# Transformer block with conditioned layer norms, causal attention and a GELU MLP

A Trainium2 kernel in raw Bass, and a series of changes to it. Each change is traced through the code, then its result is given.

Five engine programs run in one block and are ordered by named semaphores alone. The first phase turns the condition into six modulation rows, normalises the first five row blocks and stores their query, key and value products in DRAM. An attention loop of 32 iterations with four heads each then forms scores, exponentials and value sums, while rows for later iterations, and later the W1 and projection weights, are prepared beside it. A final loop over 32 row blocks applies the projection, the second norm and the MLP. Most float32 operands are split into an F32R high part and an F32R low part, so that the query, key, value, projection and MLP products take three matmuls for each 128-row slice of the contraction.

## The inputs

The reference program's inputs, by name, type and shape:

~~~text
x: float32 [8, 1024, 512]
cond_1024: float32 [8, 512]
L0_cond_Wqkv: float32 [512, 1536]
L0_cond_Wproj: float32 [512, 512]
L0_cond_bproj: float32 [512]
L0_cond_W1: float32 [512, 2048]
L0_cond_b1: float32 [2048]
L0_cond_W2: float32 [2048, 512]
L0_cond_b2: float32 [512]
L0_cond_g1: float32 [512]
L0_cond_be1: float32 [512]
L0_cond_g2: float32 [512]
L0_cond_be2: float32 [512]
L0_cond_Wada: float32 [512, 3072]
L0_cond_bada: float32 [3072]
~~~

## The kernel

This version passes the check below. Parts that the changes do not touch are left out, as marked.

~~~python
from contextlib import ExitStack
import concourse.bass as bass
from concourse import mybir
ALU = mybir.AluOpType
ACT = mybir.ActivationFunctionType
AX_X = mybir.AxisListType.X
F32 = mybir.dt.float32
F32R = mybir.dt.float32r
BF16 = mybir.dt.bfloat16
P = 128
EPS = 1e-5
MASKED = -1e30
LOWEST = -3e38
GH = 4
RA = 256
AHEAD = 5
HALF = 512
NSTEP = 12
STEPS = GH * NSTEP
RING = 8
LAG = 5
LOW_LAG = 2
POOL_LOW_LAG = 1
POOL_LOW = (1, 5, 9)
OUT_LAG = 3
def score_chunks():
    out = []
    for half in range(2):
        for kt in range(4 * (half + 1)):
            q0 = max(HALF * half, P * kt)
            out.append((half, kt, q0, HALF * (half + 1) - q0))
    return out
def max_chunks():
    out = []
    for qt in range(8):
        for part in range(1 + qt // 4):
            k0 = HALF * part
            out.append((qt, part, k0, min(HALF, P * (qt + 1) - k0)))
    return out
CHUNKS = score_chunks()
MAXES = max_chunks()
NMAX = len(MAXES) + 1
assert len(CHUNKS) == NSTEP
MAX_AT = {7: [(2, 0), (2, 1)], 8: [(2, 2)], 9: [(2, 3)], 10: [(2, 4), (2, 5)], 11: [(2, 6)],
          0: [(1, 7)], 1: [(1, 8)], 2: [(1, 9)], 3: [(1, 10)], 4: [(1, 11)], 6: [(1, NMAX - 1)]}
NEARLY = 7
JOIN_AT = 5
LN_STATS_AT, LN_TURN_AT, LN_SPLIT_AT = 1, 5, 6
A_ITEMS = ["v0", "v1"] + [f"qk{m}" for m in range(8)]
A_AT = dict(zip([10, 14, 18, 22, 26, 30, 34, 38, 42, 46], A_ITEMS))
A_NTURN, A_NITEM = 2, len(A_ITEMS)
A_N = A_NTURN + A_NITEM
ATT_AT, ATT_SPLIT_AT, BASE_AT = 2, 3, 4
PROJECT_AT = (5, 6)
RESIDUAL_AT = (6, 7)
STATS_AT, RSTD_AT, NORM_AT, TURN_AT, REST_AT = 8, 9, 10, 11, 11
ROWS_HI_AT, ROWS_LO_AT = 12, 13
FINISH_AT = OUT_LAG - 1
PIECE_AT = {14: 0, 30: 1}
PIECE_LOW_AT = {17: (0, 0), 20: (0, 1), 33: (1, 0), 36: (1, 1)}
def low_place(c):
    mine = [k for k in range(NSTEP) if (k in POOL_LOW) == (c in POOL_LOW)]
    return ("prob_lo_pool" if c in POOL_LOW else "prob_lo"), len(mine), mine.index(c) + 1
def flat(i, s):
    j, c = divmod(s, NSTEP)
    return (i - 1, j + GH, c) if j < 0 else (i, j, c)
def wait(eng, sem, value):
    if isinstance(value, int) and value <= 0:
        return
    eng.wait_ge(sem, value)
def build(nc, x, cond, Wqkv, Wproj, bproj, W1, b1, W2, b2, g1, be1, g2, be2, Wada, bada, out):
    B, T, D = x.shape
    H, HD = 16, 32
    F = W1.shape[1]
    KT = D // P
    FT = F // P
    ROWS = B * T
    QK3 = 3 * D
    SCALE = float(HD) ** -0.5
    VW = 2 * HD + 1
    NIT = B * H // GH
    NA = ROWS // RA
    NR = RA // P
    IPB = H // GH
# ... lines 85 to 87 left out
    qk_dram = nc.dram_tensor("qk_split", (2, IPB, 2, P, ROWS), F32, kind="Internal").ap()
    v_dram = nc.dram_tensor("v_split", (ROWS, H, VW), F32, kind="Internal").ap()
    o_dram = nc.dram_tensor("attended", (H, VW, ROWS), F32, kind="Internal").ap()
    r_dram = nc.dram_tensor("inverse_sums", (H, ROWS), F32, kind="Internal").ap()
    mod_dram = nc.dram_tensor("modulation", (6, B, D), F32, kind="Internal").ap()
    with ExitStack() as keep:
        sems = {}
        def sem(name):
            if name not in sems:
                sems[name] = keep.enter_context(nc.semaphore(name))
            return sems[name]
        def sb(stack, name, shape, dt=F32):
            return stack.enter_context(nc.sbuf_tensor(name, shape, dt))
        def sb_full_low(stack, name, shape):
            with nc.sbuf_tensor(name + "_full", shape, F32) as full:
                pass
            return full, sb(stack, name + "_l", shape, F32R)
        def psum(stack, name, shape):
            return stack.enter_context(nc.psum_tensor(name, shape, F32))
# ... lines 107 to 132 left out
        with nc.sbuf_tensor("wada", [P, 6, KT, D], F32) as wada:
# ... lines 134 to 184 left out
        NQKL = 6 * 16
# ... lines 186 to 191 left out
        def w2_piece(t, n):
            return t[:, 2 * n:2 * n + 2, :]
        def past(eng, name):
            eng.sem_inc(sem(f"past_{name}"), 1)
        block = keep.enter_context(nc.Block())
        @block.sync
        def _(sp):
# ... lines 199 to 204 left out
            def load_x(ia):
                wait(sp, sem("xn_ready"), ia)
                sp.dma_start(xin[:], x_rows[bass.ds(ia * RA, RA)].rearrange("(r p) d -> p r d", p=P))\
                  .then_inc(sem("x_loaded"), 16)
            load_x(0)
            for n in range(6):
                sp.dma_start(wada[:, n], wa_v[:, :, n * D:(n + 1) * D]).then_inc(sem(f"wada_loaded{n}"), 16)
                if n == 1:
                    for k in range(KT):
                        sp.dma_start(wqkv[:, k], wq_v[:, k]).then_inc(sem(f"wqkv_loaded{k}"), 16)
            for half, (first, end) in enumerate(((0, 2), (2, 6))):
                sp.wait_ge(sem("mod_ready"), end)
# ... lines 217 to 222 left out
            def load_head(i, j):
# ... lines 224 to 234 left out
                for tile, kind, order in ((kst, 1, (0, 1, 0)), (qst, 0, (0, 0, 1))):
                    for s, hl in enumerate(order):
                        sp.dma_start(tile[HD * s:HD * (s + 1), j, :].bitcast(F32),
                                     qk_dram[kind, hg, hl, HD * j:HD * (j + 1), rows]
                                     if isinstance(i, int) else
                                     qk_dram[kind, bass.ds(hg, 1), hl, HD * j:HD * (j + 1), rows]
                                     .rearrange("a p r -> (a p) r"))\
                          .then_inc(qk_loaded[j], 16)
                wait(sp, sem("pv_done"), i * (GH * NSTEP) - (GH - 1 - j) * NSTEP
                     if not isinstance(i, int) or i > 0 else 0)
                src = v_dram[rows].rearrange("(k p) h c -> p k h c", p=P)
                if isinstance(i, int):
                    src = src[:, :, hg * GH + j]
                else:
                    src = src[:, :, bass.ds(hg * GH + j, 1)].rearrange("p k h c -> p k (h c)")
                sp.dma_start(vst[:, j].bitcast(F32), src).then_inc(v_loaded[j], 16)
            def place_max(i, j):
                wait(sp, sem("max_done"), (i * GH + j + 1) * NMAX)
                sp.dma_start(qst[96:97, j, :].bitcast(F32), m_row[:, j % 2, :].bitcast(F32)).then_inc(m_loaded[j], 16)
            for j in range(GH):
                load_head(0, j)
            place_max(0, 0)
            def turn(i, with_x):
                for j in range(GH):
                    place_max(i - 1 if j < 3 else i, (j + 1) % GH)
                    load_head(i, j)
                    if j == 2 and with_x:
                        load_x(i + AHEAD)
            def load_piece(i):
                n = (i - (NIT - AHEAD)) * 2
                sp.wait_ge(sem("a_formed"), NA * A_N)
                wait(sp, sem("w1p_hi"), n)
                for q in range(2):
                    if isinstance(i, int) and i == NIT - 1:
                        src = wp_v[:, 2 * q:2 * q + 2]
                        dst = wa[:, n + q].rearrange("p (k d) -> p k d", k=2)
                    else:
                        src = w1_v[:, bass.ds(i - (NIT - AHEAD), 1), q].rearrange("p k f -> p (k f)")
                        dst = wa[:, bass.ds(n + q, 1)].rearrange("p a f -> p (a f)")
                    sp.dma_start(dst, src).then_inc(sem(f"w1p_loaded{q}"), 16)
            with sp.Fori(1, NIT - AHEAD) as i:
                turn(i, True)
            turn(NIT - AHEAD, False)
            load_piece(NIT - AHEAD)
            with sp.Fori(NIT - AHEAD + 1, NIT - 1) as i:
                turn(i, False)
                load_piece(i)
            turn(NIT - 1, False)
            load_piece(NIT - 1)
            for j in range(1, GH):
                place_max(NIT - 1, j)
            for s in range(2):
                sp.wait_ge(o_stored[s], 16 * NIT * GH)
            seg = 8
            for h in range(H):
                sp.dma_start(x1[seg * h:seg * (h + 1), 0].rearrange("p r d -> p (r d)"),
                             o_dram[h, 2 * HD].rearrange("(s r) -> s r", s=seg)).then_inc(sem("sums_loaded"), 16)
            def load_attended(u, parts=(0, 1, 2)):
                rows = bass.ds(u * RA, RA)
                wait(sp, sem("att_ready"), u)
                o_v = o_dram.rearrange("(k j) c r -> j c k r", j=GH)
                r_v = r_dram.rearrange("(k j) r -> j k r", j=GH)
                for j in range(GH):
                    for part in parts:
                        src = o_v[j, HD * part:HD * (part + 1), :, rows] if part < 2 else \
                            r_v[j, :, rows].partition_broadcast(HD)
                        sp.dma_start(oin[HD * j:HD * (j + 1), part], src).then_inc(sem("o_loaded"), 16)
            def load_gate(dst, m, u, done):
                b = u // IPB
                src = mod_dram[m, b] if isinstance(u, int) else \
                    mod_dram[m, bass.ds(b, 1)].rearrange("a d -> (a d)")
                sp.dma_start(dst, src.partition_broadcast(P)).then_inc(done, 16)
            def load_x_gate(u):
                wait(sp, sem("x1_based"), u)
                load_gate(gate1[:], 2, u, sem("gate1_loaded"))
                for dst, src in ((bias1[:, 0], bproj), (bias2[:, 0], b2)):
                    sp.dma_start(dst, src.partition_broadcast(P)).then_inc(sem("gate1_loaded"), 16)
                wait(sp, sem("turned2"), 2 * u)
                sp.dma_start(xc[:], x_rows[bass.ds(u * RA, RA)].rearrange("(r p) d -> p r d", p=P))\
                  .then_inc(sem("xc_loaded"), 16)
            def load_gate2(u, par):
                wait(sp, sem("y_added"), 2 * (u - 1) if not isinstance(u, int) or u > 0 else 0)
                load_gate(gate2[:, par], 5, u, sem("gate2_loaded"))
            def store_rows(u, par):
                sp.wait_ge(sem("y_added"), 2 * u + 2)
                sp.dma_start(out_rows[bass.ds(u * RA, RA)].rearrange("(r p) d -> p r d", p=P), x1[:, par])\
                  .then_inc(sem(f"out_stored{par}"), 16)
            def during(u, par, stores, loads):
                if stores:
                    store_rows(u - 1, 1 - par)
                load_gate2(u + 1, 1 - par)
                if loads:
                    load_attended(u + 2)
                    load_x_gate(u + 2)
# ... lines 329 to 340 left out
            during(1, 1, True, True)
            with sp.Fori(1, NA // 2 - 1) as uu:
                for par in range(2):
                    during(uu * 2 + par, par, True, True)
            during(NA - 2, 0, True, False)
            store_rows(NA - 2, 0)
            store_rows(NA - 1, 1)
# ... lines 348 to 350 left out
        def _(pe):
            pe.wait_ge(sem("ident_ready"), 2)
            pe.wait_ge(sem("silu_ready"), 1)
            for k in range(KT):
                mm = pe.transpose(psA[:, 0, k * B:(k + 1) * B], csb[:, 3, k * P:(k + 1) * P], ident[0:B, 0:B])
            mm.then_inc(sem("cond_turned"), 1)
            pe.wait_ge(sem("cond_copied"), 1)
            def modulation(first, end):
                for n in range(first, end + 1):
                    if n < end:
                        pe.wait_ge(sem(f"wada_loaded{n}"), 16)
                        wait(pe, sem("mod_ready"), n - 1)
                        for k in range(KT):
                            mm = pe.matmul(psT[0:B, n % 2, :], sT[:, k, :], wada[:, n, k, :],
                                           start=(k == 0), stop=(k == KT - 1))
                        mm.then_inc(sem("mod_formed"), 1)
                    if n > first:
                        pe.wait_ge(sem("mod_ready"), n)
                        for k in range(KT):
                            c = ((n - 1) * KT + k) * B
                            mm = pe.transpose(psO[:, int(n > 2), c:c + B], mod[:, n - 1, k * P:(k + 1) * P], ident[0:B, 0:B])
                        mm.then_inc(sem("mod_turned"), 1)
            modulation(0, 2)
            def part_a_turn(ia):
                pe.wait_ge(sem("xn_ready"), ia + 1)
                for n in range(A_NTURN):
                    wait(pe, sem("a_lo_done"), ia * A_NITEM - 1 + n if not isinstance(ia, int) or ia > 0 else 0)
                    for k in range(2):
                        for r in range(NR):
                            mm = pe.transpose(psA[:, n, k * RA + r * P:k * RA + (r + 1) * P],
                                              xn[:, r, (2 * n + k) * P:(2 * n + k + 1) * P], ident[:])
                    mm.then_inc(sem("a_formed"), 1)
            def part_a(ia, name):
                idx = A_NTURN + A_ITEMS.index(name)
                if idx == A_NTURN:
                    pe.wait_ge(sem("xm_hi"), ia + 1)
# ... lines 387 to 392 left out
                for k in range(KT):
                    if name[0] == "v":
                        r = int(name[1:])
                        for a, w in ((xm_h, wqkv_h), (xm_h, wqkv_l), (xm_l, wqkv_h)):
                            mm = pe.matmul(psA[:, idx % 2, :], a[:, k, r * P:(r + 1) * P], w[:, k, 2 * D:3 * D],
                                           start=(n == 0), stop=(n == 3 * KT - 1))
                            n += 1
                    else:
                        m = int(name[2:])
                        for a, w in ((xm_h, wqkv_h), (xm_l, wqkv_h), (xm_h, wqkv_l)):
                            mm = pe.matmul(psA[:, idx % 2, 0:RA], w[:, k, m * P:(m + 1) * P], a[:, k, :],
                                           start=(n == 0), stop=(n == 3 * KT - 1))
                            n += 1
                mm.then_inc(sem("a_formed"), 1)
            def max_item(i, j, n):
                head = i * GH + j
# ... lines 409 to 412 left out
                if n == NMAX - 1:
                    pe.wait_ge(sem("max_joined"), head + 1)
                    pe.transpose(bank[0:8, 0:P], mxc[:], ident[:]).then_inc(sem("max_formed"), 1)
                    return
                qt, part, k0, w = MAXES[n]
# ... lines 418 to 420 left out
                if diag:
                    mm = pe.matmul(bank[:, w - P:w], ident_b[:], mask_q[:], start=False, stop=True,
                                   skip_group_check=True)
                mm.then_inc(sem("max_formed"), 1)
            def scores(i, j, c):
                n = i * (GH * NSTEP) + j * NSTEP + c
# ... lines 427 to 434 left out
                if diag:
                    mm = pe.matmul(bank[:, 0:P], ident_b[:], mask_k[:], start=False, stop=True,
                                   skip_group_check=True)
                mm.then_inc(sem("scores_ready"), 1)
            def values(i, j, c):
                n = i * (GH * NSTEP) + j * NSTEP + c
# ... lines 441 to 492 left out
            def project(u, par, r):
                pe.wait_ge(sem("att_lo"), u + 1)
                wait(pe, sem("y2_done"), 2 * (u - 1) + r + 1 if not isinstance(u, int) or u > 0 else 0)
                n = 0
                for k in range(KT):
                    for a, w in ((a_h, wp_h), (a_h, wp_l), (a_l, wp_h)):
                        mm = pe.matmul(psP[:, r, :], a[:, par, k, r * P:(r + 1) * P], w[:, k, :],
                                       start=(n == 0), stop=(n == 3 * KT - 1))
                        n += 1
                mm.then_inc(sem("projected"), 1)
            def turn2(u):
                pe.wait_ge(sem("xn2_ready"), u + 1)
                for n in range(2):
                    for k in range(2):
                        for r in range(NR):
                            mm = pe.transpose(psP[:, n, k * RA + r * P:k * RA + (r + 1) * P],
                                              xc[:, r, (2 * n + k) * P:(2 * n + k + 1) * P], ident[:])
                    mm.then_inc(sem("turned2"), 1)
            def hidden(u, par, m):
                if m == 0:
# ... lines 513 to 515 left out
                for k in range(KT):
                    for w, a in ((w1_h, a_h), (w1_h, a_l), (w1_l, a_h)):
                        mm = pe.matmul(psH[:, m % 4, 0:RA], w[:, k, m * P:(m + 1) * P], a[:, par, k, :],
                                       start=(n == 0), stop=(n == 3 * KT - 1))
                        n += 1
                mm.then_inc(sem("hidden_ready"), 1)
            def mlp_out(u, m):
                if isinstance(u, int) and u == 0 and m % 2 == 0:
                    pe.wait_ge(sem("w2_lo"), m // 2 + 1)
                pe.wait_ge(sem("h_lo"), u * FT + m + 1)
                for r in range(NR):
                    if m == 0:
                        wait(pe, sem("gated2"), 2 * u - 1 + r if not isinstance(u, int) or u > 0 else 0)
                    for n, (a, w) in enumerate(((h_h, w2_h), (h_h, w2_l), (h_l, w2_h))):
                        mm = pe.matmul(psY[:, r, :], a[:, m % 4, r * P:(r + 1) * P], w[:, m, :],
                                       start=(m == 0 and n == 0), stop=(m == FT - 1 and n == 2),
                                       skip_group_check=True)
                mm.then_inc(sem("mlp_done"), 1)
            def rows(u, par, prepare):
                for m in range(FT):
# ... lines 536 to 559 left out
        def _(act):
            act.wait_ge(sem("cond_loaded"), 16)
            act.activation(csb[:, 1], csb[:, 0], ACT.Exp, scale=-1.0).then_inc(sem("cond_exp"), 1)
            act.wait_ge(sem("cond_turned"), 1)
            act.activation(sT[:].rearrange("p k b -> p (k b)"), psA[:, 0, 0:KT * B], ACT.Copy)\
               .then_inc(sem("cond_copied"), 1)
            def a_modulate(ia):
                b = ia // IPB
                for n in range(A_NTURN):
                    act.wait_ge(sem("a_formed"), ia * A_N + n + 1)
                    for k in range(2):
                        kk = 2 * n + k
                        ca, cb = (coef[:, w, b, kk:kk + 1] if isinstance(ia, int) else
                                  coef[:, w, bass.ds(b, 1), kk] for w in (0, 1))
                        a = act.activation(xm[:, kk, :], psA[:, n, k * RA:(k + 1) * RA], ACT.Identity,
                                           scale=ca, bias=cb)
                    a.then_inc(sem("a_hi_done"), 1)
# ... lines 577 to 602 left out
            def part_a(ia, name):
                a_high(ia, name)
                at = A_ITEMS.index(name)
                if at:
                    a_store(ia, A_ITEMS[at - 1])
            def exps(i, j, c):
                n = i * (GH * NSTEP) + j * NSTEP + c
                slot = (j * NSTEP + c) % RING
                w = CHUNKS[c][3]
                wait(act, sem("pv_done"), n - RING + 1)
                act.wait_ge(sem("scores_ready"), n + 1)
                act.activation(e_full[:, slot, 0:w], psT[:, c % 2, 0:w], ACT.Exp, scale=SCALE)\
                   .then_inc(sem("exp_done"), 1)
            def o_copy(i, j, half):
                head = i * GH + j
                wait(act, o_stored[half], head * 16)
                act.wait_ge(sem("pv_done"), head * NSTEP + (4 if half == 0 else NSTEP))
                act.activation(o_sb[:, half, :], psO[0:VW, half, :], ACT.Copy).then_inc(sem("o_copied"), 1)
            def o_store(i, j, half):
                act.wait_ge(sem("o_copied"), (i * GH + j) * 2 + half + 1)
                b, hg = i // IPB, i % IPB
                cols = bass.ds(b * T + half * HALF, HALF)
                dst = o_dram[hg * GH + j, :, cols] if isinstance(i, int) else \
                    o_dram[bass.ds(hg * GH + j, 1), :, cols].rearrange("a c r -> (a c) r")
                act.dma_start(dst, o_sb[:, half, :]).then_inc(o_stored[half], 16)
            def outputs(i, s):
                for half, end in ((0, 4), (1, NSTEP)):
                    for lag, what in ((0, o_copy), (1, o_store)):
                        at = s - end - LAG - lag
                        if at % NSTEP == 0 and not (isinstance(i, int) and i == 0 and at < 0):
                            ii, j, _ = flat(i, at)
                            what(ii, j, half)
            def piece_high(i, q):
                n = (i - (NIT - AHEAD)) * 2 + q
                act.wait_ge(sem(f"w1p_loaded{q}"), (i - (NIT - AHEAD) + 1) * 16)
                act.activation(wa_h[:, bass.ds(n, 1)], wa[:, bass.ds(n, 1)], ACT.Copy)\
                   .then_inc(sem("w1p_hi"), 1)
            def iteration(i, with_a):
                for s in range(STEPS):
                    outputs(i, s)
                    exps(i, *divmod(s, NSTEP))
                    if with_a and s == LN_TURN_AT:
                        a_modulate(i + AHEAD)
                    if with_a and s in A_AT:
                        part_a(i + AHEAD, A_AT[s])
                    if not with_a and s in PIECE_AT:
                        piece_high(i, PIECE_AT[s])
                if with_a:
                    a_store(i + AHEAD, A_ITEMS[-1])
            def a_products(ia):
                for name in A_ITEMS:
                    part_a(ia, name)
                a_store(ia, A_ITEMS[-1])
            for k in range(KT):
                act.wait_ge(sem(f"wqkv_loaded{k}"), 16)
                act.activation(wqkv_h[:, k, :], wqkv[:, k, :], ACT.Copy).then_inc(sem("wqkv_hi"), 1)
            act.wait_ge(sem("coef_ready"), 1)
            a_modulate(0)
            a_products(0)
            a_modulate(1)
            with act.Fori(1, AHEAD - 1) as ia:
                a_products(ia)
                a_modulate(ia + 1)
            a_products(AHEAD - 1)
            iteration(0, True)
            with act.Fori(1, NIT - AHEAD) as i:
                iteration(i, True)
            with act.Fori(NIT - AHEAD, NIT) as i:
                iteration(i, False)
            for s in range(LAG + 2):
                outputs(NIT, s)
            for half in range(2):
                act.wait_ge(o_stored[half], 16 * NIT * GH)
            for n in range(W2_PIECES):
                act.dma_start(w2_piece(w2_full, n), w2_piece(w2_v, n)).then_inc(sem(f"w2_loaded{n}"), 16)
            def modulate2(u, par):
                b = u // IPB
                for n in range(2):
                    act.wait_ge(sem("turned2"), 2 * u + n + 1)
                    for k in range(2):
                        kk = 2 * n + k
                        ca, cb = (coef[:, w, b, kk:kk + 1] if isinstance(u, int) else
                                  coef[:, w, bass.ds(b, 1), kk] for w in (2, 3))
                        a = act.activation(a_full[:, par, kk, :], psP[:, n, k * RA:(k + 1) * RA],
                                           ACT.Identity, scale=ca, bias=cb)
                    a.then_inc(sem("y2_done"), 1)
            def gelu(u, m):
                wait(act, sem("mlp_done"), u * FT + m - 3)
                act.wait_ge(sem("hidden_ready"), u * FT + m + 1)
                act.activation(h_full[:, m % 4, :], psH[:, m % 4, 0:RA], ACT.Gelu, bias=b1c[:, m:m + 1])\
                   .then_inc(sem("gelu_done"), 1)
            def rows(u, par, prepare):
                for m in range(FT):
                    gelu(u, m)
                    if prepare and m == TURN_AT:
                        modulate2(u + 1, 1 - par)
            act.wait_ge(sem("small_loaded"), 5 * 16)
            modulate2(0, 0)
            for par in range(2):
                rows(par, par, True)
            with act.Fori(1, NA // 2 - 1) as uu:
                for par in range(2):
                    rows(uu * 2 + par, par, True)
            rows(NA - 2, 0, True)
            rows(NA - 1, 1, False)
        @block.vector
        def _(dve):
            dve.memset(mx[:], LOWEST).then_inc(sem("mx_set"), 1)
            dve.memset(kst[96:97].bitcast(F32), -1.0).then_inc(sem("kst_set"), 1)
            dve.wait_ge(sem("cond_exp"), 1)
            dve.tensor_scalar_add(csb[:, 1], csb[:, 1], 1.0).then_inc(sem("silu_step"), 1)
            dve.wait_ge(sem("silu_step"), 1)
            dve.reciprocal(csb[:, 2], csb[:, 1]).then_inc(sem("silu_step"), 1)
            dve.wait_ge(sem("silu_step"), 2)
            dve.tensor_tensor(csb[:, 3], csb[:, 0], csb[:, 2], ALU.mult).then_inc(sem("silu_ready"), 1)
            def wqkv_low(k):
                dve.wait_ge(sem("wqkv_hi"), k + 1)
                dve.tensor_tensor(wqkv_l[:, k, :], wqkv[:, k, :], wqkv_h[:, k, :].bitcast(F32),
                                  ALU.subtract).then_inc(sem("wqkv_lo"), 1)
            dve.wait_ge(sem("bada_loaded"), 16)
            def modulation(first, end):
                for n in range(first, end):
                    dve.wait_ge(sem("mod_formed"), n + 1)
                    dve.tensor_tensor(mod[:, n], psT[0:B, n % 2, :], bada_sb[:, n], ALU.add)\
                       .then_inc(sem("mod_ready"), 1)
            def coefficients(c, shift, scale):
                dve.wait_ge(sem("mod_turned"), 2 + 4 * c)
                turned = psO[:, c, 0:6 * KT * B].rearrange("p (n k b) -> p n k b", n=6, k=KT)
                for k in range(KT):
                    for w in range(2):
                        dve.tensor_scalar(coef[:, 2 * c + w, :, k], turned[:, scale, k, :], 1.0,
                                          gb[:, 2 * c + w, k:k + 1], ALU.add, ALU.mult).then_inc(sem("coef_step"), 1)
                dve.wait_ge(sem("coef_step"), 2 * KT * (c + 1))
                dve.tensor_tensor(coef[:, 2 * c + 1].rearrange("p b k -> p k b"),
                                  coef[:, 2 * c + 1].rearrange("p b k -> p k b"), turned[:, shift], ALU.add)\
                   .then_inc(sem("coef_ready"), 1)
            modulation(0, 2)
            dve.wait_ge(sem("small_loaded"), 5 * 16)
            coefficients(0, 0, 1)
            for k in range(KT):
                wqkv_low(k)
            def normalise(ia):
                dve.wait_ge(sem("x_loaded"), 16 * (ia + 1))
# ... lines 746 to 753 left out
                dve.wait_ge(sem("ln_rstd"), ia + 1)
                wait(dve, sem("a_formed"), ia * A_N - A_NITEM if not isinstance(ia, int) or ia > 0 else 0)
                for r in range(NR):
                    a = dve.tensor_scalar(xn[:, r], xin[:, r], aggr[:, r, 0:1], rstd[:, r:r + 1],
                                          ALU.subtract, ALU.mult)
                a.then_inc(sem("xn_ready"), 1)
            def a_split(ia):
                dve.wait_ge(sem("a_hi_done"), ia * A_N + A_NTURN)
                wait(dve, sem("a_formed"), ia * A_N)
                dve.tensor_copy(xm_h[:], xm[:]).then_inc(sem("xm_hi"), 1)
            def a_low(ia, name):
# ... lines 765 to 770 left out
                else:
                    m = int(name[2:])
                    src, hi, lo = psA[:, idx % 2, 0:RA], qk_h[:, m % 2, :], qk_l[:, m % 2, :]
                dve.tensor_tensor(lo, src, hi.bitcast(F32), ALU.subtract).then_inc(sem("a_lo_done"), 1)
            def max_item(i, j, n):
                head = i * GH + j
                if n == NMAX - 1:
                    slot = (j - 2) % GH
                    wait(dve, m_loaded[slot], (i + (j - 2) // GH + 1) * 16)
                    dve.wait_ge(sem("max_formed"), head * NMAX + n + 1)
                    dve.tensor_copy(m_row[:, j % 2, :], psS[0:8, (j + n) % 2, 0:P]).then_inc(sem("max_done"), 1)
                    return
                qt, part, _, w = MAXES[n]
                if n == 0:
                    wait(dve, sem("max_joined"), head)
                dve.wait_ge(sem("max_formed"), head * NMAX + n + 1)
                dve.tensor_reduce(mx[:, part, qt:qt + 1], psS[:, (j + n) % 2, 0:w], AX_X, ALU.max)\
                   .then_inc(sem("max_done"), 1)
            def max_join(i, j):
                head = i * GH + j
                dve.wait_ge(sem("max_done"), head * NMAX + NMAX - 1)
                wait(dve, sem("max_done"), head * NMAX)
                dve.tensor_tensor(mxc[:], mx[:, 0], mx[:, 1], ALU.max).then_inc(sem("max_joined"), 1)
            def prob_low(i, j, c):
                n = i * (GH * NSTEP) + j * NSTEP + c
                slot = (j * NSTEP + c) % RING
                w = CHUNKS[c][3]
                dve.wait_ge(sem("prob_hi"), n + 1)
                dve.tensor_tensor(e_l[:, slot, 0:w], e_full[:, slot, 0:w], e_h[:, slot, 0:w].bitcast(F32),
                                  ALU.subtract).then_inc(sem("prob_lo"), 1)
            def low_step(i, s):
                if isinstance(i, int) and i == 0 and s < LOW_LAG:
                    return
                at = flat(i, s - LOW_LAG)
                if at[2] not in POOL_LOW:
                    prob_low(*at)
            def iteration(i, with_a, last):
                for s in range(STEPS):
                    j, c = divmod(s, NSTEP)
                    for d, n in MAX_AT.get(c, ()):
                        if not (last and j + d >= GH):
                            max_item(i + (j + d) // GH, (j + d) % GH, n)
                    if c == JOIN_AT and not (last and j + 1 >= GH):
                        max_join(i + (j + 1) // GH, (j + 1) % GH)
                    if with_a and s == LN_STATS_AT:
                        normalise(i + AHEAD)
                    if with_a and s == LN_SPLIT_AT:
                        a_split(i + AHEAD)
                    low_step(i, s)
                    if with_a and s in A_AT:
                        a_low(i + AHEAD, A_AT[s])
            normalise(0)
# ... lines 823 to 840 left out
            for head, items in ((0, NMAX), (1, NEARLY)):
                for n in range(items):
                    if n == NMAX - 1:
                        max_join(0, head)
                    max_item(0, head, n)
            iteration(0, True, False)
            with dve.Fori(1, NIT - AHEAD) as i:
                iteration(i, True, False)
            with dve.Fori(NIT - AHEAD, NIT - 1) as i:
                iteration(i, False, False)
            iteration(NIT - 1, False, True)
            for s in range(LOW_LAG):
                low_step(NIT, s)
            dve.wait_ge(sem("sums_loaded"), 16 * H)
            dve.reciprocal(x1[:, 1], x1[:, 0]).then_inc(sem("sums_inverted"), 1)
            def attended(u, par):
                dve.wait_ge(sem("o_loaded"), 12 * 16 * (u + 1))
                dve.tensor_tensor(oin[:, 0], oin[:, 0], oin[:, 1], ALU.add).then_inc(sem("att_joined"), 1)
                dve.wait_ge(sem("att_joined"), u + 1)
                wait(dve, sem("hidden_ready"), (u - 1) * FT if not isinstance(u, int) or u > 1 else 0)
                dve.tensor_tensor(a_full[:, par], oin[:, 0], oin[:, 2], ALU.mult)\
                   .then_inc(sem("att_ready"), 1)
            def attended_split(u, par):
                dve.wait_ge(sem("att_ready"), u + 1)
                dve.tensor_copy(a_h[:, par], a_full[:, par]).then_inc(sem("att_hi"), 1)
                dve.wait_ge(sem("att_hi"), u + 1)
                dve.tensor_tensor(a_l[:, par], a_full[:, par], a_h[:, par].bitcast(F32), ALU.subtract)\
                   .then_inc(sem("att_lo"), 1)
            def base(u):
                dve.wait_ge(sem("gate1_loaded"), 48 * (u + 1))
                dve.tensor_tensor(bias1[:, 0], bias1[:, 0], gate1[:], ALU.mult).then_inc(sem("bias1_ready"), 1)
                dve.wait_ge(sem("bias1_ready"), u + 1)
                dve.wait_ge(sem("xc_loaded"), 16 * (u + 1))
                dve.tensor_tensor(xc[:], xc[:], bias1[:].to_broadcast([P, NR, D]), ALU.add)\
                   .then_inc(sem("xc_based"), 1)
            def residual(u, par, r):
                dve.wait_ge(sem("projected"), u * NR + r + 1)
                wait(dve, sem("y_added"), 2 * (u - 1) + r - 1)
                dve.tensor_tensor(tmp[:, r], psP[:, r], gate1[:], ALU.mult).then_inc(sem("gated"), 1)
                dve.wait_ge(sem("gated"), u * NR + r + 1)
                if r == 0:
                    dve.wait_ge(sem("xc_based"), u + 1)
                    wait(dve, sem(f"out_stored{par}"), (u // 2) * 16 if isinstance(u, int) else u * 8 - 8 * par)
                dve.tensor_tensor(x1[:, par, r], xc[:, r], tmp[:, r], ALU.add).then_inc(sem("x1_step"), 1)
            def statistics(u, par):
                for r in range(NR):
                    dve.wait_ge(sem("x1_step"), u * NR + r + 1)
                    dve.bn_stats(stats2[:, r], x1[:, par, r]).then_inc(sem("ln2_stats"), 1)
            def deviation(u):
                for r in range(NR):
                    dve.wait_ge(sem("ln2_stats"), u * NR + r + 1)
                    past(dve, "dve")
                    dve.bn_aggr(aggr2[:, r], stats2[:, r]).then_inc(sem("ln2_aggr"), 1)
                dve.wait_ge(sem("ln2_aggr"), u * NR + NR)
                dve.tensor_scalar_add(veps2[:], aggr2[:, :, 1], EPS).then_inc(sem("ln2_veps"), 1)
            def norm(u, par):
                dve.wait_ge(sem("ln2_rstd"), u + 1)
                for r in range(NR):
                    a = dve.tensor_scalar(xc[:, r], x1[:, par, r], aggr2[:, r, 0:1], rstd2[:, r:r + 1],
                                          ALU.subtract, ALU.mult)
                a.then_inc(sem("xn2_ready"), 1)
            def rest(u, par):
                dve.wait_ge(sem("gate2_loaded"), 16 * (u + 1))
                dve.tensor_tensor(bias2[:, 0], bias2[:, 0], gate2[:, par], ALU.mult).then_inc(sem("bias2_ready"), 1)
                dve.wait_ge(sem("bias2_ready"), u + 1)
                dve.wait_ge(sem("xn2_ready"), u + 1)
                dve.tensor_tensor(x1[:, par], x1[:, par], bias2[:].to_broadcast([P, NR, D]), ALU.add)\
                   .then_inc(sem("x1_based"), 1)
            def rows_high(u, par):
                dve.wait_ge(sem("y2_done"), 2 * u + 2)
                dve.tensor_copy(a_h[:, par], a_full[:, par]).then_inc(sem("rows_hi"), 1)
            def rows_low(u, par):
                dve.wait_ge(sem("rows_hi"), u + 1)
                dve.tensor_tensor(a_l[:, par], a_full[:, par], a_h[:, par].bitcast(F32), ALU.subtract)\
                   .then_inc(sem("rows_lo"), 1)
            def hidden_high(u, m):
                dve.wait_ge(sem("gelu_done"), u * FT + m + 1)
                dve.tensor_copy(h_h[:, m % 4, :], h_full[:, m % 4, :]).then_inc(sem("h_hi"), 1)
            def finish(u, par):
                dve.wait_ge(sem("mlp_done"), (u + 1) * FT)
                for r in range(NR):
                    wait(dve, sem("x1_step"), u * NR + r + 1)
                    dve.tensor_tensor(tmp[:, r], psY[:, r], gate2[:, par], ALU.mult).then_inc(sem("gated2"), 1)
                for r in range(NR):
                    dve.wait_ge(sem("gated2"), u * NR + r + 1)
                    if r == 0:
                        dve.wait_ge(sem("x1_based"), u + 1)
                    dve.tensor_tensor(x1[:, par, r], x1[:, par, r], tmp[:, r], ALU.add).then_inc(sem("y_added"), 1)
            def prepare_step(u, par, m):
# ... lines 930 to 949 left out
            def rows(u, par, prepare):
                for m in range(FT):
                    hidden_high(u, m)
                    if m == FINISH_AT and not (isinstance(u, int) and u == 0):
                        finish(u - 1, 1 - par)
                    if prepare:
                        prepare_step(u + 1, 1 - par, m)
# ... lines 957 to 967 left out
        def _(pool):
            pool.memset(ident[:], 0.0).then_inc(sem("pool_set"), 1)
            pool.memset(ident_b[:], 0.0).then_inc(sem("pool_set"), 1)
            pool.memset(mask_q[:], 0.0).then_inc(sem("pool_set"), 1)
# ... lines 972 to 984 left out
            def low(dst, full, high):
                return pool.tensor_tensor(dst, full, high.bitcast(F32), ALU.subtract)
            def a_rstd(ia):
                pool.wait_ge(sem("ln_veps"), ia + 1)
                pool.tensor_tensor(rstd[:], veps[:], power[:], ALU.pow).then_inc(sem("ln_rstd"), 1)
            def a_split(ia):
                pool.wait_ge(sem("xm_hi"), ia + 1)
                low(xm_l[:], xm[:], xm_h[:]).then_inc(sem("xm_lo"), 1)
            def prob_high(i, j, c):
                n = i * (GH * NSTEP) + j * NSTEP + c
                slot = (j * NSTEP + c) % RING
                w = CHUNKS[c][3]
                pool.wait_ge(sem("exp_done"), n + 1)
                past(pool, "pool")
                pool.tensor_scalar(e_h[:, slot, 0:w], e_full[:, slot, 0:w], 1.0, 1.0, ALU.mult, ALU.mult)\
                    .then_inc(sem("prob_hi"), 1)
            def low_step(i, s):
                if isinstance(i, int) and i == 0 and s < POOL_LOW_LAG:
                    return
                i, j, c = flat(i, s - POOL_LOW_LAG)
                if c in POOL_LOW:
                    slot = (j * NSTEP + c) % RING
                    w = CHUNKS[c][3]
                    pool.wait_ge(sem("prob_hi"), i * (GH * NSTEP) + j * NSTEP + c + 1)
                    low(e_l[:, slot, 0:w], e_full[:, slot, 0:w], e_h[:, slot, 0:w]).then_inc(sem("prob_lo_pool"), 1)
            def piece_low(i, q, part):
                n = (i - (NIT - AHEAD)) * 2 + q
                cols = slice(part * 512, (part + 1) * 512)
                pool.wait_ge(sem("w1p_hi"), n + 1)
                low(wa_l[:, bass.ds(n, 1), cols], wa[:, bass.ds(n, 1), cols], wa_h[:, bass.ds(n, 1), cols]).then_inc(sem("w1p_lo"), 1)
# ... lines 1015 to 1036 left out
            def w2_split(n):
                pool.wait_ge(sem(f"w2_loaded{n}"), 16)
                pool.tensor_scalar(w2_piece(w2_h, n), w2_piece(w2_full, n), 1.0, 1.0, ALU.mult, ALU.mult)\
                    .then_inc(sem("w2_hi"), 1)
                pool.wait_ge(sem("w2_hi"), n + 1)
                low(w2_piece(w2_l, n), w2_piece(w2_full, n), w2_piece(w2_h, n)).then_inc(sem("w2_lo"), 1)
            def rstd_2(u):
                pool.wait_ge(sem("ln2_veps"), u + 1)
                pool.tensor_tensor(rstd2[:], veps2[:], power[:], ALU.pow).then_inc(sem("ln2_rstd"), 1)
            def hidden_low(u, m):
                pool.wait_ge(sem("h_hi"), u * FT + m + 1)
                low(h_l[:, m % 4, :], h_full[:, m % 4, :], h_h[:, m % 4, :]).then_inc(sem("h_lo"), 1)
            def rows(u, prepare):
                for m in range(FT):
                    hidden_low(u, m)
                    if prepare and m == RSTD_AT:
                        rstd_2(u + 1)
# ... lines 1054 to 1062 left out
_INS = ['x', 'cond_1024', 'L0_cond_Wqkv', 'L0_cond_Wproj', 'L0_cond_bproj', 'L0_cond_W1', 'L0_cond_b1',
        'L0_cond_W2', 'L0_cond_b2', 'L0_cond_g1', 'L0_cond_be1', 'L0_cond_g2', 'L0_cond_be2', 'L0_cond_Wada',
        'L0_cond_bada']
_BY_PARTITION = ['L0_cond_b1', 'L0_cond_g1', 'L0_cond_be1', 'L0_cond_g2', 'L0_cond_be2']
_OUTS = [((8, 1024, 512), 'float32')]
def kernel(**inputs):
# ... lines 1069 to 1074 left out
    for name in _INS:
# ... lines 1076 to 1079 left out
        args.append(nc.dram_tensor(f"in_{name}_dram", a.shape, _mybir.dt.from_np(a.dtype), kind="ExternalInput").ap())
    for i, (shape, dtype) in enumerate(_OUTS):
        dt = _mybir.dt.from_np(_np.dtype(dtype))
        args.append(nc.dram_tensor(f"out_{i}_dram", shape, dt, kind="ExternalOutput").ap())
# ... lines 1084 to 1088 left out
~~~

## The check

Each version is built for the chip and then run in the instruction-level simulator with its race detector on. The run must end, and the outputs must be finite and agree with the reference within bounds. A version can fail by a data race (a PSUM bank conflict among them), a semaphore race, a deadlock, NaN or inf, wrong values, a read of memory that it has not written, or a refusal by the build. The simulator fills memory that was never written with NaN and refuses most reads of bytes that still belong to an earlier tile.

## Change 1, to the kernel above

~~~diff
--- before.py
+++ after.py
@@ -265,7 +265,7 @@
                 sp.wait_ge(sem("a_formed"), NA * A_N)
                 wait(sp, sem("w1p_hi"), n)
                 for q in range(2):
-                    if isinstance(i, int) and i == NIT - 1:
+                    if isinstance(i, int):
                         src = wp_v[:, 2 * q:2 * q + 2]
                         dst = wa[:, n + q].rearrange("p (k d) -> p k d", k=2)
                     else:
@@ -274,9 +274,7 @@
                     sp.dma_start(dst, src).then_inc(sem(f"w1p_loaded{q}"), 16)
             with sp.Fori(1, NIT - AHEAD) as i:
                 turn(i, True)
-            turn(NIT - AHEAD, False)
-            load_piece(NIT - AHEAD)
-            with sp.Fori(NIT - AHEAD + 1, NIT - 1) as i:
+            with sp.Fori(NIT - AHEAD, NIT - 1) as i:
                 turn(i, False)
                 load_piece(i)
             turn(NIT - 1, False)
@@ -368,7 +366,7 @@
                         pe.wait_ge(sem("mod_ready"), n)
                         for k in range(KT):
                             c = ((n - 1) * KT + k) * B
-                            mm = pe.transpose(psO[:, int(n > 2), c:c + B], mod[:, n - 1, k * P:(k + 1) * P], ident[0:B, 0:B])
+                            mm = pe.transpose(psO[:, 0, c:c + B], mod[:, n - 1, k * P:(k + 1) * P], ident[0:B, 0:B])
                         mm.then_inc(sem("mod_turned"), 1)
             modulation(0, 2)
             def part_a_turn(ia):
@@ -658,9 +656,7 @@
                 act.activation(wqkv_h[:, k, :], wqkv[:, k, :], ACT.Copy).then_inc(sem("wqkv_hi"), 1)
             act.wait_ge(sem("coef_ready"), 1)
             a_modulate(0)
-            a_products(0)
-            a_modulate(1)
-            with act.Fori(1, AHEAD - 1) as ia:
+            with act.Fori(0, AHEAD - 1) as ia:
                 a_products(ia)
                 a_modulate(ia + 1)
             a_products(AHEAD - 1)
@@ -717,7 +713,7 @@
             dve.tensor_tensor(csb[:, 3], csb[:, 0], csb[:, 2], ALU.mult).then_inc(sem("silu_ready"), 1)
             def wqkv_low(k):
                 dve.wait_ge(sem("wqkv_hi"), k + 1)
-                dve.tensor_tensor(wqkv_l[:, k, :], wqkv[:, k, :], wqkv_h[:, k, :].bitcast(F32),
+                dve.tensor_tensor(wqkv[:, k, :], wqkv_l[:, k, :], wqkv_h[:, k, :].bitcast(F32),
                                   ALU.subtract).then_inc(sem("wqkv_lo"), 1)
             dve.wait_ge(sem("bada_loaded"), 16)
             def modulation(first, end):
@@ -725,9 +721,9 @@
                     dve.wait_ge(sem("mod_formed"), n + 1)
                     dve.tensor_tensor(mod[:, n], psT[0:B, n % 2, :], bada_sb[:, n], ALU.add)\
                        .then_inc(sem("mod_ready"), 1)
+            turned = psO[:, 0, 0:6 * KT * B].rearrange("p (n k b) -> p n k b", n=6, k=KT)
             def coefficients(c, shift, scale):
-                dve.wait_ge(sem("mod_turned"), 2 + 4 * c)
-                turned = psO[:, c, 0:6 * KT * B].rearrange("p (n k b) -> p n k b", n=6, k=KT)
+                dve.wait_ge(sem("mod_turned"), scale + 1)
                 for k in range(KT):
                     for w in range(2):
                         dve.tensor_scalar(coef[:, 2 * c + w, :, k], turned[:, scale, k, :], 1.0,
@@ -796,7 +792,7 @@
                 slot = (j * NSTEP + c) % RING
                 w = CHUNKS[c][3]
                 dve.wait_ge(sem("prob_hi"), n + 1)
-                dve.tensor_tensor(e_l[:, slot, 0:w], e_full[:, slot, 0:w], e_h[:, slot, 0:w].bitcast(F32),
+                dve.tensor_tensor(e_full[:, slot, 0:w], e_l[:, slot, 0:w], e_h[:, slot, 0:w].bitcast(F32),
                                   ALU.subtract).then_inc(sem("prob_lo"), 1)
             def low_step(i, s):
                 if isinstance(i, int) and i == 0 and s < LOW_LAG:
@@ -864,7 +860,7 @@
                 dve.wait_ge(sem("att_ready"), u + 1)
                 dve.tensor_copy(a_h[:, par], a_full[:, par]).then_inc(sem("att_hi"), 1)
                 dve.wait_ge(sem("att_hi"), u + 1)
-                dve.tensor_tensor(a_l[:, par], a_full[:, par], a_h[:, par].bitcast(F32), ALU.subtract)\
+                dve.tensor_tensor(a_full[:, par], a_l[:, par], a_h[:, par].bitcast(F32), ALU.subtract)\
                    .then_inc(sem("att_lo"), 1)
             def base(u):
                 dve.wait_ge(sem("gate1_loaded"), 48 * (u + 1))
@@ -911,7 +907,7 @@
                 dve.tensor_copy(a_h[:, par], a_full[:, par]).then_inc(sem("rows_hi"), 1)
             def rows_low(u, par):
                 dve.wait_ge(sem("rows_hi"), u + 1)
-                dve.tensor_tensor(a_l[:, par], a_full[:, par], a_h[:, par].bitcast(F32), ALU.subtract)\
+                dve.tensor_tensor(a_full[:, par], a_l[:, par], a_h[:, par].bitcast(F32), ALU.subtract)\
                    .then_inc(sem("rows_lo"), 1)
             def hidden_high(u, m):
                 dve.wait_ge(sem("gelu_done"), u * FT + m + 1)
~~~

It folds two peeled first iterations into `Fori` loops, tests only `isinstance(i, int)` in `load_piece`, puts all modulation transposes in bank 0 of `psO`, and exchanges full and low tiles in four subtractions. Two things are to be checked: whether the exchanged subtractions read full precision and leave F32R-rounded low parts for the matmuls, and whether no transpose writes `psO` bank 0 while `coefficients` reads it.

`sb_full_low` allocates `name + "_full"` in a `with` that ends at `pass`, and then `name + "_l"` with the same shape in the 4-byte type F32R. The low tile therefore takes the bytes that the full tile has given back. `wqkv` and `wqkv_l`, whose allocation is among the lines left out, are used as such a pair. `sp.dma_start(wqkv[:, k], wq_v[:, k])` fills those bytes through the full tile. The changed `wqkv_low` takes `wqkv_l[:, k, :]` as input and writes the F32 tile. At `k` = 0 the bytes were last written through the full tile and still belong to it, so the simulator refuses the read. On a chip the loaded words would be there.

The second place holds a real fault. `coefficients` for shift 3 and scale 4 waits for 5 turned rows, while row 5 may still be written into the same bank. On the vector queue, however, the `wqkv_low(k)` loop directly follows `coefficients(0, 0, 1)`, with only two rows added by `modulation(0, 2)`. The refused read is met first.

Verdict: it reads memory that it has not written, or goes out of bounds.

Result: the version read memory that it had not written, or went out of bounds.

~~~text
RuntimeError: Attempt to read data for sbuf tensor wqkv_l (id: 13) accessed memory that's potentially conflicting with
  - wqkv_full (line 102, 
~~~

## Change 2, to the kernel above

This one passes the check and is taken as given; some later changes start from it.

~~~diff
--- before.py
+++ after.py
@@ -658,9 +658,7 @@
                 act.activation(wqkv_h[:, k, :], wqkv[:, k, :], ACT.Copy).then_inc(sem("wqkv_hi"), 1)
             act.wait_ge(sem("coef_ready"), 1)
             a_modulate(0)
-            a_products(0)
-            a_modulate(1)
-            with act.Fori(1, AHEAD - 1) as ia:
+            with act.Fori(0, AHEAD - 1) as ia:
                 a_products(ia)
                 a_modulate(ia + 1)
             a_products(AHEAD - 1)
~~~

## Change 3, to the kernel above

~~~diff
--- before.py
+++ after.py
@@ -274,9 +274,7 @@
                     sp.dma_start(dst, src).then_inc(sem(f"w1p_loaded{q}"), 16)
             with sp.Fori(1, NIT - AHEAD) as i:
                 turn(i, True)
-            turn(NIT - AHEAD, False)
-            load_piece(NIT - AHEAD)
-            with sp.Fori(NIT - AHEAD + 1, NIT - 1) as i:
+            with sp.Fori(NIT - AHEAD, NIT - 1) as i:
                 turn(i, False)
                 load_piece(i)
             turn(NIT - 1, False)
~~~

On the sync queue, `turn(NIT - AHEAD, False)` and `load_piece(NIT - AHEAD)` become the first trip of the loop that follows them. Two things are to be checked: whether the `w1p_hi` wait in `load_piece` is satisfiable when `n` is a register holding 0, and whether the register forms in `turn` and `load_piece` address the same rows, `w1_v` piece and `wa` slots.

With B = 8 and H = 16, `NIT` is 32 and `NIT - AHEAD` is 27, so `n = (i - (NIT - AHEAD)) * 2` is 0 on the new first trip. As an integer, 0 makes `wait` return at once. As a register it issues `eng.wait_ge(sem, value)` with 0, which every count meets. Trips 28, 29 and 30 need 2, 4 and 6. `piece_high` adds 1 to `w1p_hi` per `q`, two per `i`, so each trip waits only for pieces that earlier trips loaded.

The integer 27 failed `i == NIT - 1`, so it already took the `else` branch: `bass.ds(0, 1)` of `w1_v` into `wa` slots 0 and 1. A register holding 27 gives the same piece and slots.

In `turn`, the `max_done` thresholds run from (26 * 4 + 2) * 13 = 1378 to (27 * 4 + 1) * 13 = 1417, and those of `pv_done` from 1260 to 1296, in both forms. `bass.ds(hg, 1)` and `bass.ds(hg * GH + j, 1)` select the one index that the integer form names, and `rearrange` folds it away.

Verdict: it passes the check.

Result: the version passed the check.

## Change 4, on top of change 2

~~~diff
--- before.py
+++ after.py
@@ -265,7 +265,7 @@
                 sp.wait_ge(sem("a_formed"), NA * A_N)
                 wait(sp, sem("w1p_hi"), n)
                 for q in range(2):
-                    if isinstance(i, int) and i == NIT - 1:
+                    if isinstance(i, int):
                         src = wp_v[:, 2 * q:2 * q + 2]
                         dst = wa[:, n + q].rearrange("p (k d) -> p k d", k=2)
                     else:
~~~

In `load_piece`, the branch that loads from `wp_v` is now chosen by `isinstance(i, int)` alone, without the comparison with `NIT - 1`. Two things are to be checked: whether every call of `load_piece` with a Python integer is one whose piece belongs to `wp_v`, and whether each slot of `wa` receives the weights that `hidden` and `project` later read from it.

With `NIT` = 32 and `AHEAD` = 5, the sync queue calls `load_piece` three ways: `load_piece(NIT - AHEAD)` with the Python integer 27, the `sp.Fori` loop with a register from 28 to 30, and `load_piece(NIT - 1)` with the integer 31. The changed test is true for 27 as well as for 31.

For 27, `n` is 0. The two transfers now bring `wp_v[:, 0:2]` into `wa[:, 0]` and `wp_v[:, 2:4]` into `wa[:, 1]`. The loop loads `w1_v` pieces 1, 2 and 3 into slots 2 to 7, and 31 loads `wp_v` again into slots 8 and 9. Piece 0 of the four `w1_v` pieces is never loaded by `load_piece`.

Each transfer still adds 16 to its `w1p_loaded` semaphore, so `piece_high` and `piece_low` split slots 0 and 1 without a stall, and every value is finite. `hidden` then multiplies by projection weights where a quarter of W1 belongs, so the MLP output is wrong.

Verdict: it gives wrong values.

Result: the version gave wrong values.

~~~text
output 0 (8, 1024, 512): relative error 1.542e-01 (under 2e-2 is asked for); farthest at (3, 445, 319): 3.8091788291931152 for 0.9014098644256592
~~~

## Change 5, on top of change 2

~~~diff
--- before.py
+++ after.py
@@ -265,7 +265,7 @@
                 sp.wait_ge(sem("a_formed"), NA * A_N)
                 wait(sp, sem("w1p_hi"), n)
                 for q in range(2):
-                    if isinstance(i, int) and i == NIT - 1:
+                    if isinstance(i, int):
                         src = wp_v[:, 2 * q:2 * q + 2]
                         dst = wa[:, n + q].rearrange("p (k d) -> p k d", k=2)
                     else:
@@ -274,9 +274,7 @@
                     sp.dma_start(dst, src).then_inc(sem(f"w1p_loaded{q}"), 16)
             with sp.Fori(1, NIT - AHEAD) as i:
                 turn(i, True)
-            turn(NIT - AHEAD, False)
-            load_piece(NIT - AHEAD)
-            with sp.Fori(NIT - AHEAD + 1, NIT - 1) as i:
+            with sp.Fori(NIT - AHEAD, NIT - 1) as i:
                 turn(i, False)
                 load_piece(i)
             turn(NIT - 1, False)
~~~

It selects the `wp_v` branch of `load_piece` by `isinstance(i, int)` alone, and moves the peeled `turn` and `load_piece` calls for `NIT - AHEAD` into the sync queue's loop. Two things are to be checked: whether `load_piece(NIT - 1)` is the only call that passes a Python integer, and whether the loop's first trip has the same waits, sources and `wa` slots as the peeled calls.

After the diff, `load_piece` is called inside `with sp.Fori(NIT - AHEAD, NIT - 1) as i:`, where `i` is a register from 27 to 30, and once as `load_piece(NIT - 1)` with the Python integer 31. So `isinstance(i, int)` is true only for 31. There `n` is 8, and `wp_v[:, 0:2]` and `wp_v[:, 2:4]` go to `wa` slots 8 and 9. The four register trips take `w1_v` pieces 0 to 3 into slots 0 to 7, so every slot is filled once.

On trip 27, `wait(sp, sem("w1p_hi"), n)` waits for 0, which any count meets; the peeled call skipped that wait. Its source is `bass.ds(0, 1)` of `w1_v` and its slots are 0 and 1, as the peeled integer 27 had. `turn` gives the same `pv_done` thresholds, 1260 to 1296, and still precedes `load_piece`. Over five calls each `w1p_loaded` semaphore rises by 16 to 80, and `piece_high` asks for 16, 32, 48, 64 and 80.

Verdict: it passes the check.

Result: the version passed the check.

## Change 6, on top of change 5

~~~diff
--- before.py
+++ after.py
@@ -366,7 +366,7 @@
                         pe.wait_ge(sem("mod_ready"), n)
                         for k in range(KT):
                             c = ((n - 1) * KT + k) * B
-                            mm = pe.transpose(psO[:, int(n > 2), c:c + B], mod[:, n - 1, k * P:(k + 1) * P], ident[0:B, 0:B])
+                            mm = pe.transpose(psO[:, 0, c:c + B], mod[:, n - 1, k * P:(k + 1) * P], ident[0:B, 0:B])
                         mm.then_inc(sem("mod_turned"), 1)
             modulation(0, 2)
             def part_a_turn(ia):
@@ -721,9 +721,9 @@
                     dve.wait_ge(sem("mod_formed"), n + 1)
                     dve.tensor_tensor(mod[:, n], psT[0:B, n % 2, :], bada_sb[:, n], ALU.add)\
                        .then_inc(sem("mod_ready"), 1)
+            turned = psO[:, 0, 0:6 * KT * B].rearrange("p (n k b) -> p n k b", n=6, k=KT)
             def coefficients(c, shift, scale):
-                dve.wait_ge(sem("mod_turned"), 2 + 4 * c)
-                turned = psO[:, c, 0:6 * KT * B].rearrange("p (n k b) -> p n k b", n=6, k=KT)
+                dve.wait_ge(sem("mod_turned"), scale + 1)
                 for k in range(KT):
                     for w in range(2):
                         dve.tensor_scalar(coef[:, 2 * c + w, :, k], turned[:, scale, k, :], 1.0,
~~~

All modulation transposes now go to bank 0 of `psO`, and `coefficients` reads that bank after waiting for `mod_turned` to reach `scale + 1`. Two things are to be checked: whether the transposes that `coefficients` needs are complete at that count, and whether no tensor-engine write to `psO` bank 0 can run while the vector engine reads `turned`.

On the tensor engine, `modulation` turns row `n - 1` after `pe.wait_ge(sem("mod_ready"), n)` and adds 1 to `mod_turned`, so a count of `scale + 1` means that rows 0 to `scale` are turned. `coefficients(0, 0, 1)` waits for 2 and reads rows 0 and 1. `load_gate` takes rows 2 and 5 as gates, so the call that forms `coef` 2 and 3 has shift 3 and scale 4 and waits for 5. Its inputs are complete.

Row 5 is turned at `n` = 6, now into bank 0, and its only wait on the vector engine is for `mod_ready` at 6. In the version it starts from, that call waits for `mod_turned` at 2 + 4 = 6, which needs the sixth addition; the addition therefore stands ahead of these reads in the vector queue. After count 5, reads of `turned[:, scale, k, :]` and row 5's transposes meet in one bank, and nothing orders them. The Trainium skill's page "PSUM — Partial Sum Buffer" says the hardware does not arbitrate such a pair, so this is a data race.

Verdict: it fails with a data race.

Result: the version failed with a data race.

~~~text
PsumBankConflict: PSUM bank conflict (core 0): PE WRITE(psO) and the earlier DVE READ(psO) both use PSUM bank 4, partitions 0-31, and nothing orders them: the earlier instruction is DVE instruction #57 and engine PE is only synchronized with DVE instructions through #49. Two engines may not access one 2048-byte PSUM bank within the same 32-partition quadrant at the same time, reads included and whether or not their bytes overlap (here partitions 0-127 on DVE and 0-127 on PE): the bank is one single-ported RAM per partition and the hardware does not arbitrate. On trn2 the NEFF runs to completion and NRT reports TRAINIUM_NC_ERROR_TYPE_PSUM_COLLISION (NRT_EXEC_COMPLETED_WITH_ERR, code 1004), a colliding read can return corrupted data and a colliding Activation or DVE write is mostly dropped; measured for every pairing of a PE write, an Activation read or write and a DVE read or write in one block, clean across quadrants and across banks. Order the two with a semaphore wait, or put them on different banks. (neuron-cc's scheduler fences such pairs, in a pass concourse does not run; Tile serializes the accesses to each PSUM bank.)
[cut]
~~~
